# A change to a kernel

A Trainium2 kernel in Tile. Each change is traced through the code before it is run; then its result is given, and at the end why.

## The kernel

This version passes the check below. Lines that stand in the diff are not repeated here, as marked.

~~~python
from contextlib import ExitStack
import concourse.bass as bass
import concourse.tile as tile
from concourse import mybir
from concourse.masks import make_identity
from concourse._compat import with_exitstack
F32 = mybir.dt.float32
I32 = mybir.dt.int32
AF = mybir.ActivationFunctionType
ALU = mybir.AluOpType
AX = mybir.AxisListType
P = 128
EPS = 1e-5
@with_exitstack
# ... lines 15 to 129 stand in the diff
        nc.vector.tensor_scalar_mul(nmx, mx, -1.0)
        ex = prep.tile([P, 6], F32, name="ex")
        nc.scalar.activation(ex, aw, AF.Exp, bias=nmx)
        sm = prep.tile([P, 1], F32, name="sm")
# ... lines 134 to 269 stand in the diff
    from concourse.bass_utils import run_bass_kernel_spmd
    v = {k.removeprefix("L0_cond_"): np.asarray(t) for k, t in inputs.items()}
    B, S, D = v["x"].shape
    NJ = S // P
    def cols(t):
        return t.reshape(B, P, NJ).transpose(1, 0, 2).reshape(P, B * NJ)
    def rows(t):
        return t.reshape(B, P, NJ).transpose(0, 2, 1).reshape(B, S)
    lay = {
        "x": v["x"],
        "idx_pw": cols(v["itok_BxS_0_999"]),
        "idx_c": cols(v["itok_BxS_0_4"]),
        "idx_m": cols(v["mask_BxS_ik0"]),
        "rows_c": rows(v["itok_BxS_0_4"]),
        "rows_m": rows(v["mask_BxS_ik0"]),
        "memT": v["cond_512"].T,
        "noiT": v["cond_64"].T,
        "resT": v["fside_Bx32_0"].T,
        "pw": np.concatenate([v["pw_g"], v["pw_b"]], axis=1),
        "ct": np.concatenate([v["cp_g"], v["tm_g"]], axis=1),
        "ms_g": v["ms_g"],
        "cp_bT": v["cp_b"].T,
        "tm_bT": v["tm_b"].T,
        "ms_bT": v["ms_b"].T,
        "b1c": np.stack([v[n + "_b1"] for n in ("mem", "noi", "res", "int")])
        .reshape(4, D // P, P).transpose(2, 0, 1),
        "vecs": np.stack([v[n + k] for n in ("mem", "noi", "res", "int") for k in ("_b2", "_g", "_be")]),
        "aw": v["aw"],
    }
    for n in ("mem_W1", "mem_W2", "noi_W1", "noi_W2", "res_W1", "res_W2", "int_W1", "int_W2"):
        lay[n] = v[n]
    nc = bacc.Bacc("TRN2", target_bir_lowering=False, num_devices=1)
    arrays, aps = {}, {}
    for name, t in lay.items():
        t = np.ascontiguousarray(t)
        arrays[f"in_{name}"] = t
        aps[name] = nc.dram_tensor(f"in_{name}", t.shape, mybir.dt.from_np(t.dtype), kind="ExternalInput").ap()
    out = nc.dram_tensor("out_0", (B, S, D), F32, kind="ExternalOutput").ap()
    with tile.TileContext(nc) as tc:
        kernel_body(tc, aps, out)
    r = run_bass_kernel_spmd(nc, [arrays], core_ids=[0])
    return r.results[0]["out_0"]
~~~

## The check

Each version is built for the chip and then run in the instruction-level simulator with its race detector on. The run must end, and the outputs must be finite and agree with the reference within bounds. A version can fail by a data race, a semaphore race, a deadlock, NaN or inf, wrong values, a read of memory that it has not written, or a refusal by the build. The simulator fills memory that was never written with NaN and refuses most reads of bytes that still belong to an earlier tile. Tile gives a tile its slot at its first write; tiles of one tag take their slots in the order in which the code first writes them, while other ready work may be reordered; a deadlock over slots is found when the kernel is built.

## Change 1, to the kernel above

~~~diff
--- before.py
+++ after.py
@@ -15,115 +15,236 @@
 def kernel_body(ctx: ExitStack, tc: tile.TileContext, a: dict, out: bass.AP):
     nc = tc.nc
     B, S, D = a["x"].shape
+    NT = B * S
     NJ = S // P
     NC = D // P
-    MEM = a["memT"].shape[0]
-    NR5 = a["ct"].shape[0]
+    NW = NT // S
+    Q = 4
+    L = P // Q
+    NR5 = a["tm_bT"].shape[1]
     NR3 = a["ms_g"].shape[0]
     NR = NR5 + NR3
-    X, T, SC, H = range(4)
+    NG = NR5 * NR3
+    NB1 = NG * B
+    x_rows = a["x"].rearrange("b s d -> (b s) d")
+    out_rows = out.rearrange("b s d -> (b s) d")
     const = ctx.enter_context(tc.tile_pool(name="const", bufs=1))
     xp = ctx.enter_context(tc.tile_pool(name="xp", bufs=3))
+    catp = ctx.enter_context(tc.tile_pool(name="catp", bufs=1))
+    vp = ctx.enter_context(tc.tile_pool(name="vp", bufs=3))
     gp = ctx.enter_context(tc.tile_pool(name="gp", bufs=3))
+    xnp = ctx.enter_context(tc.tile_pool(name="xnp", bufs=2))
     small = ctx.enter_context(tc.tile_pool(name="small", bufs=4))
-    ps_t = ctx.enter_context(tc.tile_pool(name="ps_t", bufs=3, space=bass.MemoryType.PSUM))
-    ps_1 = ctx.enter_context(tc.tile_pool(name="ps_1", bufs=3, space=bass.MemoryType.PSUM))
-    ps_2 = ctx.enter_context(tc.tile_pool(name="ps_2", bufs=2, space=bass.MemoryType.PSUM))
-    idx_pw = const.tile([P, B * NJ], I32, name="idx_pw")
-    idx_c = const.tile([P, B * NJ], I32, name="idx_c")
-    idx_m = const.tile([P, B * NJ], I32, name="idx_m")
-    nc.sync.dma_start(idx_pw, a["idx_pw"])
-    nc.sync.dma_start(idx_c, a["idx_c"])
-    nc.sync.dma_start(idx_m, a["idx_m"])
+    ps_1 = ctx.enter_context(tc.tile_pool(name="ps_1", bufs=4, space=bass.MemoryType.PSUM))
+    ps_2 = ctx.enter_context(tc.tile_pool(name="ps_2", bufs=4, space=bass.MemoryType.PSUM))
+    dram = ctx.enter_context(tc.tile_pool(name="dram", bufs=1, space=bass.MemoryType.DRAM))
+    pair_w = dram.tile([NG * P, NC * D], F32, name="pair_w")
+    cp_rows = dram.tile([NR5, D], F32, name="cp_rows")
+    nc.sync.dma_start(cp_rows[:, :], a["ct"][:, :D])
+    rows_1 = dram.tile([NB1, D], F32, name="rows_1")
+    rows_2 = dram.tile([NB1 + (NG - 1) * P, D], F32, name="rows_2")
+    wx_ = const.tile([P, NC, D], F32, name="wx_")
+    wh_ = const.tile([P, NC, D], F32, name="wh_")
+    w2 = const.tile([P, NC, D], F32, name="w2")
+    rows = const.tile([P, 3, D], F32, name="rows")
     ident = const.tile([P, P], F32, name="ident")
     make_identity(nc, ident)
     mhalf = const.tile([P, NJ], F32, name="mhalf")
     nc.gpsimd.memset(mhalf, -0.5)
-    rowno = const.tile([NR, 1], F32, name="rowno")
-    nc.gpsimd.iota(rowno, [[0, 1]], base=0, channel_multiplier=1,
-                   allow_small_or_imprecise_dtypes=True)
-    back = const.tile([NR, 1], F32, name="back")
-    nc.vector.tensor_scalar(back, rowno, float(NR5), -float(NR5), ALU.is_ge, ALU.mult)
-    rowid = const.tile([NR, 1], F32, name="rowid")
-    nc.vector.tensor_add(rowid, rowno, back)
-    def load(b):
-        xb = xp.tile([P, NJ, D], F32, tag="xb", name=f"xb{b}")
-        nc.sync.dma_start(xb, a["x"][b].rearrange("(p j) d -> p j d", j=NJ))
-        ii = small.tile([NR, S], I32, tag="ii", name=f"ii{b}", bufs=2)
-        nc.sync.dma_start(ii[:NR5, :], a["rows_c"][b].partition_broadcast(NR5))
-        nc.sync.dma_start(ii[NR5:, :], a["rows_m"][b].partition_broadcast(NR3))
-        return xb, ii
-    def gather(dst, table, idx, i):
-        nc.gpsimd.indirect_dma_start(
-            dst, None, table, bass.IndirectOffsetOnAxis(ap=idx[:, i : i + 1], axis=0)
-        )
-    def gathers(b, j):
-        i = b * NJ + j
-        pw = gp.tile([P, 2 * D], F32, tag="pw", name=f"pw{i}")
-        gather(pw, a["pw"], idx_pw, i)
-        ct = gp.tile([P, 2 * D], F32, tag="ct", name=f"ct{i}")
-        gather(ct, a["ct"], idx_c, i)
-        ms = gp.tile([P, D], F32, tag="ms", name=f"ms{i}")
-        gather(ms, a["ms_g"], idx_m, i)
-        return pw, ct, ms
-    def norm_cols(srcs, n, p, tag):
-        st = small.tile([P, n, 6], F32, tag="st" + tag, name="st" + tag)
-        mv = small.tile([P, n, 2], F32, tag="mv" + tag, name="mv" + tag)
-        for k, s in enumerate(srcs):
-            nc.vector.bn_stats(st[:p, k, :], s)
-            nc.vector.bn_aggr(mv[:p, k, :], st[:p, k, :])
+    tok = const.tile([P, NJ, NW], I32, name="tok")
+    i_pw = const.tile([P, NJ, NW], I32, name="i_pw")
+    i_cp = const.tile([P, NJ, NW], I32, name="i_cp")
+    prim = const.tile([P, NJ, NW], F32, name="prim")
+    i_add = const.tile([P, Q, NW], I32, name="i_add")
+    i_w = const.tile([P, Q, NW], I32, name="i_w")
+    def gather(dst, table, idx):
+        nc.gpsimd.indirect_dma_start(dst, None, table, bass.IndirectOffsetOnAxis(ap=idx, axis=0))
+    def stats(mv, k, src, p, tag):
+        st = small.tile([P, 6], F32, tag="st", name="st" + tag, bufs=8)
+        nc.vector.bn_stats(st[:p], src)
+        nc.vector.bn_aggr(mv[:p, k, :], st[:p])
+    def inv_std(mv, n, p, tag):
         ve = small.tile([P, n], F32, tag="ve" + tag, name="ve" + tag)
         nc.vector.tensor_scalar_add(ve[:p], mv[:p, :, 1], EPS)
         rs = small.tile([P, n], F32, tag="rs" + tag, name="rs" + tag)
         nc.gpsimd.tensor_tensor(rs[:p], ve[:p], mhalf[:p, :n], ALU.pow)
-        return mv, rs
+        return rs
     def neg_mean(mv, rs, n, tag):
         nm = small.tile([P, n], F32, tag="nm" + tag, name="nm" + tag)
         nc.vector.scalar_tensor_tensor(nm, mv[:, :, 0], -1.0, rs, ALU.mult, ALU.mult)
         return nm
-    loaded = {0: load(0)}
-    gathered = {(0, 0): gathers(0, 0), (0, 1): gathers(0, 1)}
-    wm = const.tile([P, 4, NC, D], F32, name="wm")
-    w2 = const.tile([P, NC, D], F32, name="w2")
-    bt = const.tile([NR, D], F32, name="bt")
-    bb = const.tile([P, NC, B], F32, name="bb")
-    rows = const.tile([P, 3, D], F32, name="rows")
-    wx = const.tile([P, 6], F32, name="wx")
-    with tc.tile_pool(name="prep", bufs=2) as prep:
+    def rot_tile(blk, name):
+        return catp.tile([P, Q, NC, NJ, L], F32, tag=f"rot{blk}", name=name)
+    def turn(rot, j, src):
+        nc.vector.transpose(rot[:, :, :, j, :].rearrange("p q c t -> p c q t"),
+                            src.rearrange("p (c q t) -> p c q t", c=NC, q=Q))
+    def spread(rot, blk, name):
+        cat = catp.tile([P, Q, NC, P], F32, tag=f"cat{blk}", name=name)
+        for q in range(Q):
+            for g in range(Q):
+                nc.sync.dma_start(cat[q * L : (q + 1) * L, g].rearrange("p c t -> p (c t)"),
+                                  rot[g * L : (g + 1) * L, q].rearrange("p c j t -> p (c j t)"))
+        return cat
+    def gather_x(st):
+        w = st["w"]
+        st["xb"] = xb = xp.tile([P, NJ, D], F32, tag="xb", name=f"xb{w}")
+        for j in range(NJ):
+            gather(xb[:, j, :], x_rows, tok[:, j, w : w + 1])
+    def gather_h(st, j):
+        w = st["w"]
+        pw = gp.tile([P, 2 * D], F32, tag="pw", name=f"pw{w}_{j}")
+        gather(pw, a["pw"], i_pw[:, j, w : w + 1])
+        cp = gp.tile([P, D], F32, tag="cp", name=f"cp{w}_{j}")
+        gather(cp, cp_rows[:, :], i_cp[:, j, w : w + 1])
+        st["g", j] = pw, cp
+    def gather_w(st, g):
+        w = st["w"]
+        st["v", g] = v = vp.tile([P, NC, D], F32, tag="v", name=f"v{w}_{g}")
+        gather(v.rearrange("p c f -> p (c f)"), pair_w[:, :], i_w[:, g, w : w + 1])
+    def gather_add(st, g):
+        w = st["w"]
+        st["add", g] = t = gp.tile([P, D], F32, tag="add", name=f"add{w}_{g}", bufs=4)
+        gather(t, rows_2[:, :], i_add[:, g, w : w + 1])
+    def x_stats(st):
+        w = st["w"]
+        mv = small.tile([P, NJ, 2], F32, tag="mvx", name="mvx", bufs=2)
+        for j in range(NJ):
+            stats(mv, j, st["xb"][:, j, :], P, "x")
+        st["rs"] = inv_std(mv, NJ, P, "x")
+        st["nm"] = neg_mean(mv, st["rs"], NJ, "x")
+        for k in ("rs", "nm"):
+            st["m" + k] = m = small.tile([P, NJ], F32, tag="m" + k, name="m" + k)
+            nc.vector.tensor_mul(m, st[k], prim[:, :, w])
+    def norm(st, j, rs, nm, tag):
+        t = xnp.tile([P, D], F32, tag=tag, name=f"{tag}{st['w']}_{j}")
+        nc.scalar.activation(t, st["xb"][:, j, :], AF.Identity, bias=st[nm][:, j : j + 1],
+                             scale=st[rs][:, j : j + 1])
+        return t
+    def turn_x(st, j):
+        if j == 0:
+            st["rX"] = rot_tile("X", f"rX{st['w']}")
+        turn(st["rX"], j, st["xb"][:, j, :])
+    def turn_v(st, j):
+        if j == 0:
+            st["rV"] = rot_tile("V", f"rV{st['w']}")
+        turn(st["rV"], j, norm(st, j, "mrs", "mnm", "xm"))
+    def front_a(st, j):
+        pw, _ = st["g", j]
+        xn = norm(st, j, "rs", "nm", "xn")
+        nc.vector.tensor_mul(pw[:, :D], xn, pw[:, :D])
+        nc.vector.tensor_add(pw[:, :D], pw[:, :D], pw[:, D:])
+        mv = small.tile([P, 1, 2], F32, tag="mvh", name="mvh")
+        stats(mv, 0, pw[:, :D], P, "h")
+        st["hs", j] = mv, inv_std(mv, 1, P, "h")
+    def front_b(st, j):
+        if j == 0:
+            st["rH"] = rot_tile("H", f"rH{st['w']}")
+        pw, cp = st.pop(("g", j))
+        mv, rs = st.pop(("hs", j))
+        nm = neg_mean(mv, rs, 1, "h")
+        nc.scalar.activation(pw[:, :D], pw[:, :D], AF.Identity, bias=nm, scale=rs)
+        nc.vector.tensor_mul(pw[:, :D], pw[:, :D], cp)
+        turn(st["rH"], j, pw[:, :D])
+    def shift_x(st, j):
+        nc.gpsimd.tensor_add(st["xb"][:, j, :], st["xb"][:, j, :], rows[:, 2, :])
+    def layer1(st, blk, g):
+        if blk == "X":
+            st["p1", g] = ps_1.tile([P, D], F32, tag="p1", name=f"p1_{st['w']}_{g}")
+        wt = {"X": wx_, "V": st.get(("v", g)), "H": wh_}[blk]
+        for c in range(NC):
+            nc.tensor.matmul(st["p1", g], st["c" + blk][:, g, c, :], wt[:, c, :],
+                             start=(blk == "X" and c == 0), stop=(blk == "H" and c == NC - 1))
+    def hidden(st, g):
+        t = st["add", g]
+        nc.vector.tensor_add(t, st["p1", g], t)
+        nc.scalar.activation(t, t, AF.Silu)
+    def turn_z(st, g):
+        if g == 0:
+            st["rZ"] = rot_tile("Z", f"rZ{st['w']}")
+        turn(st["rZ"], g, st["add", g])
+    def layer2(st, j):
+        st["p2", j] = p2 = ps_2.tile([P, D], F32, tag="p2", name=f"p2_{st['w']}_{j}")
+        for c in range(NC):
+            nc.tensor.matmul(p2, st["cZ"][:, j, c, :], w2[:, c, :], start=(c == 0), stop=(c == NC - 1))
+    def last_a(st, j):
+        if j == 0:
+            st["mvy"] = small.tile([P, NJ, 2], F32, tag="mvy", name="mvy", bufs=2)
+            st["y"] = yp.tile([P, NJ, D], F32, tag="y", name=f"y{st['w']}")
+        y = st["y"][:, j, :]
+        nc.vector.tensor_add(y, st["p2", j], rows[:, 0, :])
+        stats(st["mvy"], j, y, P, "y")
+    def last_b(st, j):
+        if j == 0:
+            st["rsy"] = inv_std(st["mvy"], NJ, P, "y")
+        y = st["y"][:, j, :]
+        nc.vector.scalar_tensor_tensor(y, y, st["mvy"][:, j, 0:1], rows[:, 1, :], ALU.subtract, ALU.mult)
+        nc.vector.scalar_tensor_tensor(y, y, st["rsy"][:, j : j + 1], st["xb"][:, j, :], ALU.mult, ALU.add)
+    def put_out(st, j):
+        w = st["w"]
+        nc.gpsimd.indirect_dma_start(out_rows, bass.IndirectOffsetOnAxis(ap=tok[:, j, w : w + 1], axis=0),
+                                     st["y"][:, j, :], None)
+    yp = ctx.enter_context(tc.tile_pool(name="yp", bufs=1))
+    with tc.tile_pool(name="prep", bufs=1) as prep:
+        idx = prep.tile([P, 3, B * NJ], I32, name="idx")
+        for k, nm in enumerate(("idx_c", "idx_m", "idx_pw")):
+            nc.sync.dma_start(idx[:, k, :], a[nm])
         aw = prep.tile([P, 6], F32, name="aw")
         nc.scalar.dma_start(aw, a["aw"].partition_broadcast(P))
-        b1c = prep.tile([P, 4, NC], F32, name="b1c", bufs=1)
-        nc.scalar.dma_start(b1c, a["b1c"])
-        stT, w1s, w2s, w1x, rws = [], [], [], [], []
-        for s, nm in enumerate(("mem", "noi", "res")):
+        tg = gp.tile([P, D], F32, tag="cp", name="tg")[:NR]
+        nc.scalar.dma_start(tg[:NR5], a["ct"][:, D:])
+        nc.scalar.dma_start(tg[NR5:], a["ms_g"])
+        ws = yp.tile([P, NC, D], F32, tag="y", name="ws")
+        nc.sync.dma_start(ws, a["int_W1"][5 * D :].rearrange("(c p) n -> p c n", p=P))
+        wt = rot_tile("X", "wt").rearrange("p q c j t -> p q (c j t)")
+        nc.sync.dma_start(wt, a["int_W1"][D : 2 * D].rearrange("(c p) n -> p c n", p=P))
+        stT, w1s, w2s, w1x = [], [], [], []
+        wb = xp.tile([P, NJ, D], F32, tag="xb", name="w1s")
+        at = 0
+        for nm in ("mem", "noi", "res"):
             k = a[nm + "T"].shape[0]
             kk = min(k, P)
             n = k // kk
-            t = prep.tile([kk, n, B], F32, tag="stT", name="stT" + nm, bufs=3)
+            t = prep.tile([kk, n, B], F32, name="stT" + nm)
             nc.scalar.dma_start(t, a[nm + "T"].rearrange("(c p) b -> p c b", p=kk))
             stT.append(t)
-            t = prep.tile([kk, n, D], F32, tag="w1s", name="w1s" + nm)
+            t = wb[:kk, at : at + n, :]
+            at += n
             nc.scalar.dma_start(t, a[nm + "_W1"].rearrange("(c p) f -> p c f", p=kk))
             w1s.append(t)
-            t = prep.tile([P, NC, D], F32, tag="w2s", name="w2s" + nm)
-            nc.scalar.dma_start(t, a[nm + "_W2"].rearrange("(c p) f -> p c f", p=P))
+        b1c = prep.tile([P, 4, NC], F32, name="b1c")
+        nc.scalar.dma_start(b1c, a["b1c"])
+        for s, nm in enumerate(("mem", "noi", "res")):
+            t = w2 if s == 2 else rot_tile("HZ"[s], "w2s" + nm).rearrange("p q c j t -> p q (c j t)")
+            nc.sync.dma_start(t, a[nm + "_W2"].rearrange("(c p) f -> p c f", p=P))
             w2s.append(t)
-            t = prep.tile([B, 3, D], F32, tag="rws", name="rws" + nm)
-            nc.scalar.dma_start(t, a["vecs"][3 * s : 3 * s + 3].partition_broadcast(B))
-            rws.append(t)
-            t = prep.tile([P, NC, D], F32, tag="w1x", name="w1x" + nm)
-            nc.scalar.dma_start(
-                t, a["int_W1"][(2 + s) * D : (3 + s) * D].rearrange("(c p) f -> p c f", p=P))
+        for s in range(3):
+            t = catp.tile([P, Q, NC, P], F32, tag=f"cat{'XHZ'[s]}", name=f"w1x{s}").rearrange("p g c t -> p g (c t)")
+            nc.sync.dma_start(t, a["int_W1"][(2 + s) * D : (3 + s) * D].rearrange("(c p) n -> p c n", p=P))
             w1x.append(t)
-        for blk, src in ((T, 1), (SC, 5), (H, 0)):
-            nc.sync.dma_start(
-                wm[:, blk], a["int_W1"][src * D : (src + 1) * D].rearrange("(c p) f -> p c f", p=P))
-        tabs = prep.tile([P, 3, NC, NR], F32, name="tabs", bufs=1)
-        nc.vector.memset(tabs, 0.0)
+        nc.sync.dma_start(wh_, a["int_W1"][:D].rearrange("(c p) n -> p c n", p=P))
+        vr = gp.tile([P, D], F32, tag="cp", name="vr")[:9]
+        nc.scalar.dma_start(vr, a["vecs"][:9])
+        rb2 = xnp.tile([P, D], F32, tag="xm", name="rb2")
+        for s in range(3):
+            nc.scalar.dma_start(rb2[s * L : (s + 1) * L], a["vecs"][3 * s].partition_broadcast(L))
+        tabs = prep.tile([P, 3, NC, L], F32, name="tabs")
+        nc.gpsimd.memset(tabs, 0.0)
         for k, (nm, lo, hi) in enumerate((("tm_bT", 0, NR5), ("ms_bT", NR5, NR), ("cp_bT", 0, NR5))):
             nc.sync.dma_start(tabs[:, k, :, lo:hi], a[nm].rearrange("(c p) r -> p c r", p=P))
-        nc.sync.dma_start(w2, a["int_W2"].rearrange("(c p) f -> p c f", p=P))
         nc.sync.dma_start(rows, a["vecs"][9:12].partition_broadcast(P))
+        def iota(name, shape, pattern, base=0, step=0):
+            t = prep.tile([P] + shape, F32, name=name)
+            nc.gpsimd.iota(t, pattern, base=base, channel_multiplier=step, allow_small_or_imprecise_dtypes=True)
+            return t
+        i_grp = iota("i_grp", [NG], [[1, NG]])
+        i_col = iota("i_col", [P], [[1, P]])
+        i_row = iota("i_row", [1], [[0, 1]], step=1)
+        tri = prep.tile([P, P], F32, name="tri")
+        nc.vector.tensor_scalar(tri, i_col, i_row, None, ALU.is_gt)
+        ones = prep.tile([P, P], F32, name="ones")
+        nc.vector.memset(ones, 1.0)
+        nid = iota("nid", [B, NJ], [[S, B], [1, NJ]], step=NJ)
+        NQ = B * NJ
         mx = prep.tile([P, 1], F32, name="mx")
         nc.vector.tensor_reduce(mx, aw, AX.X, ALU.max)
         nmx = prep.tile([P, 1], F32, name="nmx")
@@ -134,136 +255,395 @@
         nc.vector.tensor_reduce(sm, ex, AX.X, ALU.add)
         rsm = prep.tile([P, 1], F32, name="rsm")
         nc.vector.reciprocal(rsm, sm)
+        wx = prep.tile([P, 6], F32, name="wx")
         nc.vector.tensor_scalar_mul(wx, ex, rsm)
-        for k in range(3):
-            w = wx[:, 2 + k : 3 + k]
-            if k == 0:
-                nc.vector.tensor_scalar_mul(wm[:, X], w1x[k], w)
+        cmp_ = prep.tile([P, 3, NQ], F32, name="cmp_")
+        nc.vector.tensor_copy(cmp_, idx)
+        grp = prep.tile([P, 1, NQ], F32, name="grp")
+        nc.vector.scalar_tensor_tensor(grp[:, 0, :], cmp_[:, 1, :], float(NR5), cmp_[:, 0, :], ALU.mult, ALU.add)
+        work = [vp.tile([P, NC, D], F32, tag="v", name=f"work{k}").rearrange("p c f -> p (c f)")[:, : NG * NQ]
+                for k in range(3)]
+        of_grp, run, tmp = work
+        def by_grp(t):
+            return t.rearrange("p (g q) -> p g q", g=NG)
+        nc.vector.tensor_tensor(by_grp(of_grp), grp.to_broadcast([P, NG, NQ]),
+                                i_grp.unsqueeze(2).to_broadcast([P, NG, NQ]), ALU.is_equal)
+        nc.vector.tensor_tensor_scan(run, of_grp, of_grp, 0.0, ALU.add, ALU.max)
+        upto = prep.tile([P, NG + 1], F32, name="upto")
+        nc.vector.memset(upto[:, :1], 0.0)
+        nc.vector.tensor_copy(upto[:, 1:], by_grp(run)[:, :, NQ - 1])
+        cnt = prep.tile([P, NG], F32, name="cnt")
+        nc.vector.tensor_sub(cnt, upto[:, 1:], upto[:, :NG])
+        pc = ps_2.tile([P, 2, NG], F32, tag="p2", name="pc")
+        nc.tensor.matmul(pc[:, 0, :], tri, cnt, start=True, stop=True)
+        nc.tensor.matmul(pc[:, 1, :], ones, cnt, start=True, stop=True)
+        tot = prep.tile([P, NG], F32, name="tot")
+        nc.vector.tensor_copy(tot, pc[:, 1, :])
+        ends = prep.tile([P, NG], F32, name="ends")
+        nc.vector.tensor_tensor_scan(ends, tot, tot, 0.0, ALU.add, ALU.max)
+        begs = prep.tile([P, NG], F32, name="begs")
+        nc.vector.tensor_sub(begs, ends, tot)
+        base = prep.tile([P, NG], F32, name="base")
+        nc.vector.tensor_sub(base, pc[:, 0, :], upto[:, :NG])
+        nc.vector.scalar_tensor_tensor(base, base, -1.0, begs, ALU.add, ALU.add)
+        nc.vector.tensor_tensor(by_grp(tmp), by_grp(run), base.unsqueeze(2).to_broadcast([P, NG, NQ]), ALU.add)
+        nc.vector.tensor_mul(tmp, tmp, of_grp)
+        pos = prep.tile([P, NQ], F32, name="pos")
+        nc.vector.tensor_reduce(pos, tmp.rearrange("p (g q) -> p q g", g=NG), AX.X, ALU.add)
+        def row_col(pos, n, tag):
+            pi = prep.tile([P, n], I32, name="pi" + tag)
+            nc.vector.tensor_copy(pi, pos)
+            t = prep.tile([P, 3, n], I32, name="rc" + tag)
+            nc.vector.tensor_scalar(t[:, 0], pi, P - 1, None, ALU.bitwise_and)
+            sh = (P * Q).bit_length() - 1
+            up = NW.bit_length() - 1
+            lo = P.bit_length() - 1
+            nc.vector.tensor_scalar(t[:, 1], pi, lo - up, (Q - 1) << up, ALU.logical_shift_right, ALU.bitwise_and)
+            nc.vector.tensor_scalar(t[:, 2], pi, sh, None, ALU.logical_shift_right)
+            f = prep.tile([P, 3, n], F32, name="rf" + tag)
+            nc.vector.tensor_copy(f, t)
+            nc.vector.tensor_add(f[:, 1], f[:, 1], f[:, 2])
+            return f[:, 0], f[:, 1]
+        prow, pcol = row_col(pos, NQ, "t")
+        h1 = prep.tile([P, NC, 3, L], F32, name="h1")
+        nc.gpsimd.memset(h1, 0.0)
+        for s in range(3):
+            n = stT[s].shape[1]
+            ph = ps_1.tile([P, NC, B], F32, tag="p1", name=f"ph{s}")
+            for c in range(NC):
+                for k in range(n):
+                    nc.tensor.matmul(ph[:, c, :], w1s[s][:, k, c * P : (c + 1) * P], stT[s][:, k, :],
+                                     start=(k == 0), stop=(k == n - 1))
+            for c in range(NC):
+                nc.scalar.activation(h1[:, c, s, :B], ph[:, c, :], AF.Silu, bias=b1c[:, s, c : c + 1])
+        pn = ps_2.tile([P, 2, NQ], F32, tag="p2", name="pn")
+        U = 4
+        for q0 in range(0, NQ, U):
+            oh = gp.tile([P, U, 2 * P], F32, tag="pw", name=f"oh{q0}")
+            for u in range(U):
+                q = q0 + u
+                nc.vector.tensor_scalar(oh[:, u, :P], i_col, prow[:, q : q + 1], None, ALU.is_equal)
+                nc.vector.tensor_scalar(oh[:, u, P : P + NQ], i_col[:, :NQ], pcol[:, q : q + 1],
+                                        nid.rearrange("p b j -> p (b j)")[:, q : q + 1], ALU.is_equal, ALU.mult)
+                nc.gpsimd.tensor_scalar(oh[:, u, P + NQ :], i_col[:, :NQ], pcol[:, q : q + 1],
+                                        cmp_[:, 2, q : q + 1], ALU.is_equal, ALU.mult)
+                nc.tensor.matmul(pn.rearrange("p v q -> p (v q)"), oh[:, u, :P], oh[:, u, P:],
+                                 start=(q == 0), stop=(q == NQ - 1))
+        at_n = prep.tile([P, 2, Q, NW], F32, name="at_n")
+        nc.vector.tensor_copy(at_n.rearrange("p v g w -> p v (g w)"), pn)
+        def swap(dst, src, n):
+            for g in range(Q):
+                for j in range(NJ):
+                    nc.tensor.matmul(dst[g * L : (g + 1) * L, j], ident[:, j * L : (j + 1) * L], src[:, g],
+                                     start=True, stop=True)
+        pf = ps_2.tile([P, NJ, 2, NW], F32, tag="p2", name="pf")
+        swap(pf, at_n.rearrange("p v g w -> p g v w"), 2 * NW)
+        nc.vector.tensor_copy(tok, pf[:, :, 0, :])
+        nc.vector.tensor_copy(i_pw, pf[:, :, 1, :])
+        def pair_at(t, name):
+            g = prep.tile([P, Q * NW], F32, name=name)
+            nc.vector.tensor_scalar(g, t, ends[:, 0:1], None, ALU.is_ge)
+            for k in range(1, NG - 1):
+                nc.vector.scalar_tensor_tensor(g, t, ends[:, k : k + 1], g, ALU.is_ge, ALU.add)
+            return g
+        def at_f(name, step):
+            t = prep.tile([P, NJ, NW], F32, name=name)
+            for g in range(Q):
+                nc.gpsimd.iota(t[g * L : (g + 1) * L], [[L * step, NJ], [S, NW]], base=g * P,
+                               channel_multiplier=step, allow_small_or_imprecise_dtypes=True)
+            return t.rearrange("p j w -> p (j w)")
+        bpos = prep.tile([P, NG], F32, name="bpos")
+        nc.vector.tensor_scalar_min(bpos, begs, float(NT - 1))
+        _, bcol = row_col(bpos, NG, "b")
+        NX = 4 * Q
+        e_of = work[0][:, : NG * NQ].rearrange("p (g q) -> p g q", g=NG)
+        nc.vector.tensor_tensor(e_of, i_col[:, :NQ].unsqueeze(1).to_broadcast([P, NG, NQ]),
+                                bcol.unsqueeze(2).to_broadcast([P, NG, NQ]), ALU.is_equal)
+        nc.vector.tensor_mul(e_of, e_of, at_n[:, 0].rearrange("p g w -> p (g w)").unsqueeze(1)
+                             .to_broadcast([P, NG, NQ]))
+        n_x = prep.tile([P, NX // Q, Q], F32, name="n_x")
+        nc.vector.memset(n_x, 0.0)
+        nc.vector.tensor_reduce(n_x.rearrange("p e g -> p (e g)")[:, :NG], e_of, AX.X, ALU.add)
+        px = ps_2.tile([P, NJ, NX // Q], F32, tag="p2", name="px")
+        swap(px, n_x.rearrange("p e g -> p g e"), NX // Q)
+        tok_x = prep.tile([P, NJ, NX // Q], I32, name="tok_x")
+        nc.vector.tensor_copy(tok_x, px)
+        def batch_of(src, n, tag):
+            i = prep.tile([P, n], I32, name="bi" + tag)
+            nc.vector.tensor_copy(i, src)
+            nc.vector.tensor_scalar(i, i, S.bit_length() - 1, None, ALU.logical_shift_right)
+            f = prep.tile([P, n], F32, name="bf" + tag)
+            nc.vector.tensor_copy(f, i)
+            return f
+        bx = batch_of(n_x.rearrange("p e g -> p (e g)"), NX, "x")
+        i_addx = prep.tile([P, NX], I32, name="i_addx")
+        nc.vector.scalar_tensor_tensor(i_addx[:, :NG], i_grp, float(B), bx[:, :NG], ALU.mult, ALU.add)
+        g_f = pair_at(at_f("s_f", 1), "g_f")
+        g0_f = pair_at(at_f("s0_f", 0), "g0_f")
+        nc.vector.tensor_tensor(prim.rearrange("p j w -> p (j w)"), g_f, g0_f, ALU.is_equal)
+        m_f = prep.tile([P, Q * NW], F32, name="m_f")
+        nc.vector.tensor_scalar(m_f, g_f, float(NR5), None, ALU.is_ge)
+        for k in range(2, NR3):
+            nc.vector.scalar_tensor_tensor(m_f, g_f, float(k * NR5), m_f, ALU.is_ge, ALU.add)
+        nc.vector.scalar_tensor_tensor(i_cp.rearrange("p j w -> p (j w)"), m_f, -float(NR5), g_f, ALU.mult, ALU.add)
+        s_n = iota("s_n", [Q, NW], [[P, Q], [S, NW]], step=1).rearrange("p g w -> p (g w)")
+        s0_n = iota("s0_n", [Q, NW], [[P, Q], [S, NW]]).rearrange("p g w -> p (g w)")
+        g_n = pair_at(s_n, "g_n")
+        g0_n = pair_at(s0_n, "g0_n")
+        nc.vector.tensor_scalar(i_w.rearrange("p g w -> p (g w)"), g0_n, float(P), i_row, ALU.mult, ALU.add)
+        b_n = batch_of(at_n[:, 0].rearrange("p g w -> p (g w)"), Q * NW, "n")
+        own = prep.tile([P, Q * NW], F32, name="own")
+        nc.vector.tensor_scalar(own, g_n, float(P), i_row, ALU.mult, ALU.add)
+        nc.vector.tensor_scalar_add(own, own, float(NB1 - P))
+        com = prep.tile([P, Q * NW], F32, name="com")
+        nc.vector.scalar_tensor_tensor(com, g_n, float(B), b_n, ALU.mult, ALU.add)
+        nc.vector.tensor_sub(com, com, own)
+        nc.vector.tensor_tensor(g0_n, g_n, g0_n, ALU.is_equal)
+        nc.vector.tensor_mul(com, com, g0_n)
+        nc.vector.tensor_add(i_add.rearrange("p g w -> p (g w)"), com, own)
+        sel = prep.tile([P, L], F32, name="sel")
+        nc.vector.tensor_add(sel, ident[:, :L], ident[:, L : 2 * L])
+        nc.vector.tensor_add(sel, sel, ident[:, 2 * L : 3 * L])
+        nc.vector.tensor_add(sel, sel, ident[:, 3 * L :])
+        hs = ps_1.tile([P, D], F32, tag="p1", name="hs")
+        for s in range(3):
+            po = ps_1.tile([P, D], F32, tag="p1", name=f"po{s}")
+            for c in range(NC):
+                nc.tensor.matmul(po[c * L : (c + 1) * L], h1[:, c, s, :], w2s[s][:, c, :], start=True, stop=True)
+            ev = xnp.tile([P, D], F32, tag="xn", name=f"ev{s}")
+            nc.scalar.copy(ev, po)
+            nc.tensor.matmul(hs[s * L : (s + 1) * L], sel, ev, start=True, stop=True)
+        NS = 3 * L
+        nc.sync.dma_start(w2, a["int_W2"].rearrange("(c p) f -> p c f", p=P))
+        hr = rb2[:NS]
+        nc.vector.tensor_add(hr, hs[:NS], rb2[:NS])
+        mv = small.tile([P, 1, 2], F32, tag="mvc", name="mvc")
+        stats(mv, 0, hr, NS, "c")
+        rs = inv_std(mv, 1, NS, "c")
+        nc.vector.tensor_scalar(hr, hr, mv[:NS, 0, 0:1], rs[:NS], ALU.subtract, ALU.mult)
+        pv = ps_1.tile([P, NC, 3, 3], F32, tag="p1", name="pv")
+        for c in range(NC):
+            nc.tensor.transpose(pv[:, c].rearrange("p s v -> p (s v)"), vr[:, c * P : (c + 1) * P], ident[:9, :9])
+        gb = prep.tile([P, NC, 3, 3], F32, name="gb")
+        for s in range(3):
+            nc.vector.tensor_scalar_mul(gb[:, :, s], pv[:, :, s], wx[:, 2 + s : 3 + s])
+        pg = ps_1.tile([P, NC, NR], F32, tag="p1", name="pg")
+        for c in range(NC):
+            nc.tensor.transpose(pg[:, c], tg[:, c * P : (c + 1) * P], ident[:NR, :NR])
+        sc = prep.tile([P, NC, NR], F32, name="sc")
+        nc.vector.tensor_scalar_mul(sc[:, :, :NR5], pg[:, :, :NR5], wx[:, 1:2])
+        nc.vector.tensor_scalar_mul(sc[:, :, NR5:], pg[:, :, NR5:], wx[:, 5:6])
+        pt = ps_1.tile([P, NC, 3, L], F32, tag="p1", name="pt")
+        for c in range(NC):
+            nc.tensor.transpose(pt[:, c].rearrange("p s b -> p (s b)"), hr[:, c * P : (c + 1) * P], ident[:NS, :NS])
+        hTc = prep.tile([P, NC, 3, L], F32, name="hTc")
+        nc.vector.tensor_mul(hTc, pt, gb[:, :, :, 1:2].to_broadcast([P, NC, 3, L]))
+        nc.vector.tensor_add(hTc, hTc, gb[:, :, :, 2:3].to_broadcast([P, NC, 3, L]))
+        pb = ps_1.tile([P, D], F32, tag="p1", name="pb")
+        for s in range(3):
+            for c in range(NC):
+                nc.tensor.matmul(pb[c * L : (c + 1) * L], hTc[:, c, s, :], w1x[s][:, c, :],
+                                 start=(s == 0), stop=(s == 2))
+        nc.scalar.mul(wh_, wh_, wx[:, 0:1])
+        nc.vector.tensor_scalar_mul(tabs[:, 0], tabs[:, 0], wx[:, 1:2])
+        nc.vector.tensor_scalar_mul(tabs[:, 1], tabs[:, 1], wx[:, 5:6])
+        pbt = ps_1.tile([P, D], F32, tag="p1", name="pbt")
+        for k, m in enumerate((wt, ws, wh_)):
+            for c in range(NC):
+                nc.tensor.matmul(pbt[c * L : (c + 1) * L], tabs[:, k, c, :], m[:, c, :],
+                                 start=(k == 0), stop=(k == 2))
+        br = xnp.tile([P, D], F32, tag="xn", name="br")
+        nc.scalar.copy(br, pb)
+        br2 = xnp.tile([P, D], F32, tag="xn", name="br2")
+        nc.scalar.copy(br2, pbt)
+        inq = prep.tile([P, 1], F32, name="inq")
+        for q in range(Q):
+            nc.gpsimd.iota(inq[q * L : (q + 1) * L], [[0, 1]], base=0, channel_multiplier=1,
+                           allow_small_or_imprecise_dtypes=True)
+        pick = prep.tile([P, 2, NB1], F32, name="pick")
+        cc = prep.tile([P, NR3, NR5, B], F32, name="cc")
+        flat = cc.rearrange("p m c b -> p (m c b)")
+        nc.gpsimd.iota(cc, [[0, NR3], [0, NR5], [1, B]], base=0, channel_multiplier=0,
+                       allow_small_or_imprecise_dtypes=True)
+        nc.vector.tensor_scalar(pick[:, 0], flat, inq, None, ALU.is_equal)
+        nc.gpsimd.iota(cc, [[0, NR3], [1, NR5], [0, B]], base=0, channel_multiplier=0,
+                       allow_small_or_imprecise_dtypes=True)
+        nc.vector.tensor_scalar(pick[:, 1], flat, inq, None, ALU.is_equal)
+        nc.gpsimd.iota(cc, [[1, NR3], [0, NR5], [0, B]], base=NR5, channel_multiplier=0,
+                       allow_small_or_imprecise_dtypes=True)
+        nc.vector.scalar_tensor_tensor(pick[:, 1], flat, inq, pick[:, 1], ALU.is_equal, ALU.add)
+        HB = NB1 // 2
+        b1r = gp.tile([P, D], F32, tag="add", name="b1r", bufs=4)[:, : NC * HB].rearrange("p (c n) -> p c n", c=NC)
+        nc.vector.tensor_copy(b1r, b1c[:, 3, :].unsqueeze(2).to_broadcast([P, NC, HB]))
+        for h in range(2):
+            pr = ps_1.tile([P, D], F32, tag="p1", name=f"pr{h}")[:HB]
+            nc.tensor.matmul(pr, pick[:, 0, h * HB : (h + 1) * HB], br, start=True, stop=False)
+            nc.tensor.matmul(pr, pick[:, 1, h * HB : (h + 1) * HB], br2, start=False, stop=False)
+            for c in range(NC):
+                nc.tensor.matmul(pr[:, c * P : (c + 1) * P], b1r[:, c, :], ident,
+                                 start=False, stop=(c == NC - 1))
+            t = gp.tile([P, D], F32, tag="add", name=f"rows{h}", bufs=4)[:HB]
+            nc.scalar.copy(t, pr)
+            nc.sync.dma_start(rows_1[h * HB : (h + 1) * HB, :], t)
+            nc.sync.dma_start(rows_2[h * HB : (h + 1) * HB, :], t)
+        nc.scalar.mul(wx_, w1x[0], wx[:, 2:3])
+        nc.vector.scalar_tensor_tensor(wx_, w1x[1], wx[:, 3:4], wx_, ALU.mult, ALU.add)
+        nc.vector.scalar_tensor_tensor(wx_, w1x[2], wx[:, 4:5], wx_, ALU.mult, ALU.add)
+        bm = rot_tile("Z", "bm").rearrange("p q c j t -> p q (c j t)")
+        def pair(m, c):
+            if c == 0:
+                for k in range(NC):
+                    nc.scalar.activation(bm[:, k], ws[:, k], AF.Identity, scale=sc[:, k, NR5 + m : NR5 + m + 1])
+            g = m * NR5 + c
+            v = vp.tile([P, NC, D], F32, tag="v", name=f"pair{g}")
+            for k in range(NC):
+                nc.vector.scalar_tensor_tensor(v[:, k], wt[:, k], sc[:, k, c : c + 1], bm[:, k], ALU.mult, ALU.add)
+            nc.sync.dma_start(pair_w[g * P : (g + 1) * P, :], v.rearrange("p c f -> p (c f)"))
+            return v
+        for e in range(NX // Q):
+            st = {"w": f"e{e}"}
+            st["xb"] = xb = xp.tile([P, NJ, D], F32, tag="xb", name=f"xbe{e}")
+            for j in range(NJ):
+                gather(xb[:, j, :], x_rows, tok_x[:, j, e : e + 1])
+            mv = small.tile([P, NJ, 2], F32, tag="mvx", name="mvx", bufs=2)
+            for j in range(NJ):
+                stats(mv, j, xb[:, j, :], P, "x")
+            st["mrs"] = inv_std(mv, NJ, P, "x")
+            st["mnm"] = neg_mean(mv, st["mrs"], NJ, "x")
+            for j in range(NJ):
+                turn_v(st, j)
+            st["cV"] = spread(st["rV"], "V", f"cVe{e}")
+            for g in range(Q):
+                k = e * Q + g
+                if k == NG:
+                    break
+                v = pair(k // NR5, k % NR5)
+                if k == 0:
+                    continue
+                pe = ps_2.tile([P, D], F32, tag="p2", name=f"pe{k}")
+                for c in range(NC):
+                    nc.tensor.matmul(pe, st["cV"][:, g, c, :], v[:, c, :], start=(c == 0), stop=(c == NC - 1))
+                t = gp.tile([P, D], F32, tag="add", name=f"adde{k}", bufs=4)
+                gather(t, rows_1[:, :], i_addx[:, k : k + 1])
+                nc.vector.tensor_add(t, pe, t)
+                nc.sync.dma_start(rows_2[NB1 + (k - 1) * P : NB1 + k * P, :], t)
+    st = {"w": 0}
+    gather_x(st)
+    x_stats(st)
+    for j in range(NJ):
+        turn_x(st, j)
+        turn_v(st, j)
+    st["cX"] = spread(st["rX"], "X", "cX0")
+    st["cV"] = spread(st["rV"], "V", "cV0")
+    for j in range(3):
+        gather_h(st, j)
+    for g in range(3):
+        gather_w(st, g)
+    for j in range(NJ):
+        front_a(st, j)
+        front_b(st, j)
+        if j == 0:
+            gather_h(st, 3)
+    st["cH"] = spread(st["rH"], "H", "cH0")
+    nx = {"w": 1}
+    gather_x(nx)
+    for j in range(3):
+        gather_h(nx, j)
+    def finish_hidden(st, k):
+        if 0 <= k < 4:
+            hidden(st, k)
+        if 1 <= k < 5:
+            turn_z(st, k - 1)
+        if k == 4:
+            st["cZ"] = spread(st["rZ"], "Z", f"cZ{st['w']}")
+    prev = None
+    for w in range(NW):
+        nn = {"w": w + 2} if w + 2 < NW else None
+        for s in range(16):
+            blk, g = divmod(s, 4)
+            if blk == 0:
+                layer1(st, "X", g)
+            elif blk == 1:
+                layer1(st, "V", g)
+            elif blk == 2:
+                if prev is not None:
+                    layer2(prev, g)
             else:
-                nc.vector.scalar_tensor_tensor(wm[:, X], w1x[k], w, wm[:, X], ALU.mult, ALU.add)
-        for blk, src in ((T, 1), (SC, 5), (H, 0)):
-            nc.scalar.mul(wm[:, blk], wm[:, blk], wx[:, src : src + 1])
-        for s in range(3):
-            kk, n = stT[s].shape[0], stT[s].shape[1]
-            h1 = prep.tile([P, NC, B], F32, tag="h1", name=f"h1_{s}")
-            for c in range(NC):
-                ph = ps_t.tile([P, B], F32, tag="tp", name=f"ph{s}{c}")
-                for k in range(n):
-                    nc.tensor.matmul(ph, w1s[s][:, k, c * P : (c + 1) * P], stT[s][:, k, :],
-                                     start=(k == 0), stop=(k == n - 1))
-                nc.scalar.activation(h1[:, c, :], ph, AF.Silu, bias=b1c[:, s, c : c + 1])
-            po = ps_2.tile([B, D], F32, tag="p2", name=f"po{s}")
-            for c in range(NC):
-                nc.tensor.matmul(po, h1[:, c, :], w2s[s][:, c, :], start=(c == 0), stop=(c == NC - 1))
-            hr = prep.tile([B, D], F32, tag="hr", name=f"hr{s}")
-            nc.vector.tensor_add(hr, po, rws[s][:, 0, :])
-            mv, rs = norm_cols([hr], 1, B, "y")
-            nc.vector.tensor_scalar(hr, hr, mv[:B, 0, 0:1], rs[:B], ALU.subtract, ALU.mult)
-            nc.vector.tensor_mul(hr, hr, rws[s][:, 1, :])
-            nc.vector.tensor_add(hr, hr, rws[s][:, 2, :])
-            nc.vector.tensor_scalar_mul(hr, hr, wx[:B, 2 + s : 3 + s])
-            pt = ps_t.tile([P, NC, B], F32, tag="tp", name=f"pt{s}")
-            for c in range(NC):
-                nc.tensor.transpose(pt[:, c, :], hr[:, c * P : (c + 1) * P], ident[:B, :B])
-            hT = prep.tile([P, NC, B], F32, tag="hTc", name=f"hTc{s}")
-            nc.vector.tensor_copy(hT, pt)
-            for c in range(NC):
-                pb = ps_1.tile([P, B], F32, tag="p1", name=f"pb{s}{c}")
-                for k in range(NC):
-                    nc.tensor.matmul(pb, w1x[s][:, k, c * P : (c + 1) * P], hT[:, k, :],
-                                     start=(k == 0), stop=(k == NC - 1))
-                if s == 0:
-                    nc.vector.tensor_scalar_add(bb[:, c, :], pb, b1c[:, 3, c : c + 1])
-                else:
-                    nc.vector.tensor_add(bb[:, c, :], bb[:, c, :], pb)
-        pbt = ps_2.tile([NR, D], F32, tag="p2", name="pbt")
-        for k, blk in enumerate((T, SC, H)):
-            for c in range(NC):
-                nc.tensor.matmul(pbt, tabs[:, k, c, :], wm[:, blk, c, :],
-                                 start=(k == 0 and c == 0), stop=(k == 2 and c == NC - 1))
-        nc.vector.tensor_copy(bt, pbt)
-    wp = ctx.enter_context(tc.tile_pool(name="wp", bufs=2))
-    def begin(b):
-        xb, ii = loaded.pop(b)
-        mv, rs = norm_cols([xb[:, j, :] for j in range(NJ)], NJ, P, "x")
-        nm = neg_mean(mv, rs, NJ, "x")
-        oh = wp.tile([NR, S], F32, tag="oh", name=f"oh{b}")
-        nc.vector.tensor_scalar(oh, ii, rowid, None, ALU.is_equal)
-        cat = [wp.tile([P, NC, S], F32, tag=f"cat{k}", name=f"cat{k}_{b}") for k in range(4)]
-        return dict(b=b, xb=xb, rs=rs, nm=nm, oh=oh, cat=cat)
-    def turn(st, blk, j, src, eng):
-        tp = ps_t.tile([P, NC, P], F32, tag="tp", name=f"tp{st['b']}_{j}_{blk}")
-        for c in range(NC):
-            nc.tensor.transpose(tp[:, c, :], src[:, c * P : (c + 1) * P], ident)
-        dst = st["cat"][blk][:, :, j * P : (j + 1) * P]
-        if eng is nc.scalar:
-            nc.scalar.copy(dst, tp)
-        else:
-            nc.vector.tensor_copy(dst, tp)
-    def front(st, j):
-        b, xb = st["b"], st["xb"]
-        pw, ct, ms = gathered.pop((b, j))
-        turn(st, X, j, xb[:, j, :], nc.scalar)
-        xn = wp.tile([P, D], F32, tag="xn", name=f"xn{b}_{j}")
-        nc.scalar.activation(xn, xb[:, j, :], AF.Identity,
-                             bias=st["nm"][:, j : j + 1], scale=st["rs"][:, j : j + 1])
-        nc.vector.tensor_mul(ct[:, D:], xn, ct[:, D:])
-        turn(st, T, j, ct[:, D:], nc.scalar)
-        nc.gpsimd.tensor_mul(ms, xn, ms)
-        turn(st, SC, j, ms, nc.vector)
-        nc.vector.tensor_mul(pw[:, :D], xn, pw[:, :D])
-        nc.vector.tensor_add(pw[:, :D], pw[:, :D], pw[:, D:])
-        mv, rs = norm_cols([pw[:, :D]], 1, P, "h")
-        nm = neg_mean(mv, rs, 1, "h")
-        nc.scalar.activation(pw[:, :D], pw[:, :D], AF.Identity, bias=nm, scale=rs)
-        nc.vector.tensor_mul(pw[:, :D], pw[:, :D], ct[:, :D])
-        turn(st, H, j, pw[:, :D], nc.vector)
-        nc.gpsimd.tensor_add(xb[:, j, :], xb[:, j, :], rows[:, 2, :])
-    def layer1(st, c):
-        b, cat = st["b"], st["cat"]
-        cs = slice(c * P, (c + 1) * P)
-        p1 = ps_1.tile([P, S], F32, tag="p1", name=f"p1_{b}_{c}")
-        nc.tensor.matmul(p1, bt[:, cs], st["oh"], start=True, stop=False)
-        for blk in range(4):
-            for k in range(NC):
-                nc.tensor.matmul(p1, wm[:, blk, k, cs], cat[blk][:, k, :], start=False,
-                                 stop=(blk == 3 and k == NC - 1))
-        hT = wp.tile([P, S], F32, tag="hT", name=f"hT{b}_{c}", bufs=6)
-        nc.scalar.activation(hT, p1, AF.Silu, bias=bb[:, c, b : b + 1])
-        return hT
-    def layer2(st, hTs, j):
-        b, xb = st["b"], st["xb"]
-        p2 = ps_2.tile([P, D], F32, tag="p2", name=f"p2_{b}_{j}")
-        for c in range(NC):
-            nc.tensor.matmul(p2, hTs[c][:, j * P : (j + 1) * P], w2[:, c, :],
-                             start=(c == 0), stop=(c == NC - 1))
-        y = wp.tile([P, D], F32, tag="y", name=f"y{b}_{j}", bufs=3)
-        nc.vector.tensor_add(y, p2, rows[:, 0, :])
-        mv, rs = norm_cols([y], 1, P, "y")
+                layer1(st, "H", g)
+            if prev is not None and s < 2:
+                finish_hidden(prev, s + 3)
+            if s >= 13:
+                finish_hidden(st, s - 13)
+            if prev is not None:
+                if 9 <= s < 13:
+                    last_a(prev, s - 9)
+                elif s >= 13:
+                    last_b(prev, s - 13)
+                if s >= 14:
+                    put_out(prev, s - 14)
+            if s == 0 and w >= 2:
+                last_b(older, 3)
+                put_out(older, 2)
+                put_out(older, 3)
+            if s == 5:
+                gather_w(st, 3)
+            elif s in (6, 7, 8) and nx is not None:
+                gather_w(nx, s - 6)
+            if 9 <= s < 13:
+                gather_add(st, s - 9)
+            if nx is not None:
+                if s == 1 and w > 0:
+                    gather_x(nx)
+                elif s == 2:
+                    x_stats(nx)
+                elif s == 3:
+                    for j in range(NJ):
+                        turn_x(nx, j)
+                elif s == 4:
+                    nx["cX"] = spread(nx["rX"], "X", f"cX{w + 1}")
+                    turn_v(nx, 0)
+                    turn_v(nx, 1)
+                elif s == 5:
+                    turn_v(nx, 2)
+                    turn_v(nx, 3)
+                    front_a(nx, 0)
+                elif s == 6:
+                    front_a(nx, 1)
+                    front_b(nx, 0)
+                    gather_h(nx, 3)
+                elif s in (7, 8):
+                    front_a(nx, s - 5)
+                    front_b(nx, s - 6)
+                    if nn is not None:
+                        gather_h(nn, s - 7)
+                    if s == 8:
+                        nx["cV"] = spread(nx["rV"], "V", f"cV{w + 1}")
+                elif s == 9:
+                    front_b(nx, 3)
+                    if nn is not None:
+                        gather_h(nn, 2)
+            if s >= 10 and s < 14:
+                shift_x(st, s - 10)
+            if s == 15 and nx is not None:
+                nx["cH"] = spread(nx["rH"], "H", f"cH{w + 1}")
+        older, prev, st, nx = prev, st, nx, nn
+    last_b(older, 3)
+    put_out(older, 2)
+    put_out(older, 3)
+    finish_hidden(prev, 3)
+    finish_hidden(prev, 4)
+    for j in range(NJ):
+        layer2(prev, j)
+    prev["y"] = yp.tile([P, NJ, D], F32, tag="y", name="y_last")
+    for j in range(NJ):
+        y = prev["y"][:, j, :]
+        nc.vector.tensor_add(y, prev["p2", j], rows[:, 0, :])
+        mv = small.tile([P, 1, 2], F32, tag="mvh", name="mvl")
+        stats(mv, 0, y, P, "y")
+        rs = inv_std(mv, 1, P, "h")
         nc.vector.scalar_tensor_tensor(y, y, mv[:, 0, 0:1], rows[:, 1, :], ALU.subtract, ALU.mult)
-        nc.vector.scalar_tensor_tensor(y, y, rs, xb[:, j, :], ALU.mult, ALU.add)
-        nc.scalar.dma_start(out[b].rearrange("(p j) d -> p j d", j=NJ)[:, j, :], y)
-    def ahead(b, j):
-        i = b * NJ + j + 2
-        if i < B * NJ:
-            gathered[divmod(i, NJ)] = gathers(*divmod(i, NJ))
-        if j == 0 and b + 1 < B:
-            loaded[b + 1] = load(b + 1)
-    st = begin(0)
-    for j in range(NJ):
-        ahead(0, j)
-        front(st, j)
-    for b in range(B):
-        nxt = begin(b + 1) if b + 1 < B else None
-        hTs = []
-        for c in range(NC):
-            hTs.append(layer1(st, c))
-            if nxt is not None and c < NJ:
-                ahead(b + 1, c)
-                front(nxt, c)
-        for j in range(NJ):
-            layer2(st, hTs, j)
-        st = nxt
+        nc.vector.scalar_tensor_tensor(y, y, rs, prev["xb"][:, j, :], ALU.mult, ALU.add)
+        put_out(prev, j)
 def kernel(**inputs):
     import numpy as np
     import concourse.bacc as bacc
~~~

### Trace

1. The hunks, in order.
   - Pools: `ps_t` goes. `ps_1` and `ps_2` get 4 buffers each. `catp`, `vp`, `xnp`, `yp` and a DRAM pool (`pair_w`, `cp_rows`, `rows_1`, `rows_2`) are added.
   - Helpers: gathers by sorted token, VectorE transposes into `rot*`, DMA spreads into `cat*`, two layers, and a scatter to `out_rows`.
   - Prep: weights are staged in tiles of tags `xb`, `y`, `rot*`, `cat*` and `cp`. Tokens are sorted by the pair (c, m), and pair weights and additive rows go to DRAM.
   - Main loop: 16 slots per window, with prefetch of the next windows and a tail for the last.

2. Shapes.
   - `rot_tile(...)` is `[P, 4, NC, NJ, 32]`, read as `p q (c j t)` and filled from `(c p) n -> p c n`. With `wt[:, c, :]` then multiplied into the D-wide `pbt`, this forces NC = 4, D = 512 and NC·NJ·32 = 512, so NJ = 4 and S = 512.
   - `oh[:, u, P + NQ :]` is as wide as `i_col[:, :NQ]`, so 128 − NQ = NQ. Hence NQ = 64, B = 16, NW = 16.
   - With five and three table rows NG = 15, NB1 = 240, HB = 120.

3. PSUM space. Two tags with 4 buffers each make 8 banks. `p1` and `p2` are `[P, 512]` fp32, one bank each, so the budget is exactly met.

4. SBUF bytes per partition, padded to 32.
   - const: 3×8192 + 6144 + 512 + 32 + 6×256 = 32800. xp 24576. catp 8×8192 = 65536. vp 24576. gp 12288 + 6144 + 8192 = 26624. xnp 8192. yp 8192.
   - small: `st` 256, `mvx` and `mvy` 128, fourteen tags at 128 = 1792, so 2176. Subtotal 192672.
   - prep: early inputs through `tabs` 2784; iotas, `tri`, `ones`, `nid` 1888; softmax 192; `cmp_`, `grp` 1024; counts 384; `pos` and its row/column tiles 2048; `h1`, `at_n` 2048; f-side 1024; b-side 512; the next five small tiles 320; n-side with `m_f` 2304; `sel`, `gb`, `sc`, `hTc` 1952; `inq`, `pick`, `cc` 2912. Sum 19392.
   - Total 212064 against about 212992 (about 208 KiB, the usable figure the Trainium skill gives in "SBUF — State Buffer"). It fits with 928 bytes left.

5. Staging of first-layer condition weights. The lines are `wb = xp.tile([P, NJ, D], F32, tag="xb", name="w1s")` and, per condition, `t = wb[:kk, at : at + n, :]` then `at += n`. Does the middle dimension hold all three?
   - NJ is 4 by step 2.
   - `"memT": v["cond_512"].T` has 512 rows by its name. Then kk = 128, n = 4, the slice is `wb[:128, 0:4]` and `at` becomes 4. This fills the tile.
   - `noi` comes from `cond_64`: kk = 64, n = 1, slice `wb[:64, 4:5]`. Index 4 lies past a dimension of 4.
   - `res` comes from `fside_Bx32_0`: kk = 32, n = 1, slice `wb[:32, 5:6]`, also outside.
   - Six places are needed and four exist. A clamped slice would be empty and not match the source `[64, 1, 512]`; a checked slice is refused.
   - One doubt remains: the width is read from the input's name. With 256 rows the sum would be 2+1+1 = 4 and fit.

6. Sort indices. `row_col` takes `pos & 127` as row and `(pos >> 3) & 48`, which is 16·g, plus `pos >> 9` as column. For pos 700: row 60, g = 1, w = 1, column 17; 512 + 128 + 60 = 700. The swap puts row j·32+t of block g on partition g·32+t, and `at_f` starts each quadrant at `g * P` with step 32 in j, so both agree.

7. PSUM accumulation. In `pbt` the outer loop is k and the four c groups interleave. Each writes `pbt[c * L : (c + 1) * L]`, its own 32-partition quadrant. The clear at `start` covers only written quadrants (the Trainium skill, "PSUM — Partial Sum Buffer"), so no sum is lost. `pb` has the same form, and the c groups of `ph` run one after another. In `pr` a single start precedes all partial columns.

8. Rows for shared blocks. `rows_2` has 240 + 14·128 = 2032 rows. For g = 14 and row 127, `own` is 14·128 + 127 + 112 = 2031, the last row. The k = 1 store begins at 240, matching g = 1, row 0. Every row read is written earlier by `rows{h}` or `adde{k}`.

9. Slots in the loop.
   - `xb` has 3 buffers: at s = 1 of window w, windows w and w−1 are live, while w−2 ends with `last_b(older, 3)` at s = 0.
   - `y` has 1 buffer: `put_out(older, 3)` at s = 0 precedes the next first write at s = 9.
   - `add` has 4 buffers, and `turn_z(prev, 3)` at s = 1 comes before the gathers at s = 9.
   - `pw` has 3 buffers: `gather_h(nx, 3)` follows `front_b(nx, 0)`. No cycle appears.

10. Operands. `hidden` and `last_a` read one PSUM tensor each. Integer shifts pair only with `bitwise_and`. GpSimd touches SBUF only, and the column-tiled outputs start at 0, 32, 64 and 96.

11. Weighing. Sorting, accumulation, slots and space close, the last by 928 bytes. What stays open is `wb[:kk, at : at + n, :]`: under the dimensions the names give, it asks for places 4 and 5 of a dimension of 4 while the kernel is being built, before any instruction runs. The forecast is a refusal by the build, with real doubt because the 512 is taken from a name.

Verdict before the run: the build refuses it (chance of passing: 42 in 100).

### Result

The version passed the check. It also gave the right result on a Trainium2 chip.

## Why change 1 passed

A near version was refused by the build:

~~~text
ValueError: Not enough space for pool "prep" with 28.6875 kb per partition, max_allocated=0 in MemoryType.SB. There was 13.6875 kb per partition left
  Pool allocated at kernel.py:185
  line 687, in kernel: kernel_body(tc, aps, out)
~~~

From that version to this one (the hunks that bear on the fault; 2 others are left out):

~~~diff
--- before.py
+++ after.py
@@ -40,6 +40,8 @@
     dram = ctx.enter_context(tc.tile_pool(name="dram", bufs=1, space=bass.MemoryType.DRAM))
     pair_w = dram.tile([NG * P, NC * D], F32, name="pair_w")
+    cp_rows = dram.tile([NR5, D], F32, name="cp_rows")
+    nc.sync.dma_start(cp_rows[:, :], a["ct"][:, :D])
     rows_1 = dram.tile([NB1, D], F32, name="rows_1")
-    rows_2 = dram.tile([NB1 + NG * P, D], F32, name="rows_2")
+    rows_2 = dram.tile([NB1 + (NG - 1) * P, D], F32, name="rows_2")
     wx_ = const.tile([P, NC, D], F32, name="wx_")
     wh_ = const.tile([P, NC, D], F32, name="wh_")
@@ -93,6 +95,6 @@
         pw = gp.tile([P, 2 * D], F32, tag="pw", name=f"pw{w}_{j}")
         gather(pw, a["pw"], i_pw[:, j, w : w + 1])
-        cp = gp.tile([P, 2 * D], F32, tag="cp", name=f"cp{w}_{j}")
-        gather(cp, a["ct"], i_cp[:, j, w : w + 1])
+        cp = gp.tile([P, D], F32, tag="cp", name=f"cp{w}_{j}")
+        gather(cp, cp_rows[:, :], i_cp[:, j, w : w + 1])
         st["g", j] = pw, cp
     def gather_w(st, g):
@@ -142,5 +144,5 @@
         nm = neg_mean(mv, rs, 1, "h")
         nc.scalar.activation(pw[:, :D], pw[:, :D], AF.Identity, bias=nm, scale=rs)
-        nc.vector.tensor_mul(pw[:, :D], pw[:, :D], cp[:, :D])
+        nc.vector.tensor_mul(pw[:, :D], pw[:, :D], cp)
         turn(st["rH"], j, pw[:, :D])
     def shift_x(st, j):
@@ -189,5 +191,5 @@
         aw = prep.tile([P, 6], F32, name="aw")
         nc.scalar.dma_start(aw, a["aw"].partition_broadcast(P))
-        tg = gp.tile([P, 2 * D], F32, tag="cp", name="tg")[:NR, :D]
+        tg = gp.tile([P, D], F32, tag="cp", name="tg")[:NR]
         nc.scalar.dma_start(tg[:NR5], a["ct"][:, D:])
         nc.scalar.dma_start(tg[NR5:], a["ms_g"])
@@ -221,5 +223,5 @@
             w1x.append(t)
         nc.sync.dma_start(wh_, a["int_W1"][:D].rearrange("(c p) n -> p c n", p=P))
-        vr = gp.tile([P, 2 * D], F32, tag="cp", name="vr")[:9, :D]
+        vr = gp.tile([P, D], F32, tag="cp", name="vr")[:9]
         nc.scalar.dma_start(vr, a["vecs"][:9])
         rb2 = xnp.tile([P, D], F32, tag="xm", name="rb2")
@@ -472,5 +474,5 @@
         nc.vector.scalar_tensor_tensor(pick[:, 1], flat, inq, pick[:, 1], ALU.is_equal, ALU.add)
         HB = NB1 // 2
-        b1r = prep.tile([P, NC, HB], F32, name="b1r")
+        b1r = gp.tile([P, D], F32, tag="add", name="b1r", bufs=4)[:, : NC * HB].rearrange("p (c n) -> p c n", c=NC)
         nc.vector.tensor_copy(b1r, b1c[:, 3, :].unsqueeze(2).to_broadcast([P, NC, HB]))
         for h in range(2):
@@ -488,5 +490,5 @@
         nc.vector.scalar_tensor_tensor(wx_, w1x[1], wx[:, 3:4], wx_, ALU.mult, ALU.add)
         nc.vector.scalar_tensor_tensor(wx_, w1x[2], wx[:, 4:5], wx_, ALU.mult, ALU.add)
-        bm = prep.tile([P, NC, D], F32, name="bm")
+        bm = rot_tile("Z", "bm").rearrange("p q c j t -> p q (c j t)")
         def pair(m, c):
             if c == 0:
~~~

The likeliest place to break was SBUF space when pool `prep` opens. The rule comes from the message: the pool's whole need must fit in what earlier pools leave. The near version needed 28.6875 KB and had 13.6875 KB.

Three edits close that 15 KB gap. The gathered tile became `cp = gp.tile([P, D], F32, tag="cp", ...)`, fed from `cp_rows`, and `tg` and `vr` shrank with it. With D = 512 and three slots this frees 3 × 2048 = 6144 bytes, so 19.6875 KB are left. `bm` moved to `rot_tile("Z", "bm")`, saving 8 KB of `prep`, and `b1r` moved into tag `add`, saving 4 × 120 × 4 = 1920 bytes. The need falls to 18.8125 KB, and 0.875 KB (896 bytes) remain.

The borrowed slots are free by then. Slot `rotZ` last held `w2snoi`, read by the `po` matmuls before `bm` is written. Tag `add` has four slots, and `b1r` with the two `rows{h}` tiles takes three. Narrowing `cp` loses nothing, because `front_b` needs only the first half of `ct`, which `cp_rows` holds.

The trace in hindsight. Step 5 went wrong. It took `v["cond_512"]` to be 512 wide from its name and concluded that "Six places are needed and four exist". No printed line gives that width. What is printed, `t = wb[:kk, at : at + n, :]` with NJ = 4, yields only a condition: the three values of n must sum to at most 4. The step itself noted that 256 rows would fit; the run makes such a width likely, though no shape was printed. The verdict should not have rested on an unseen shape.

Step 4 reached the real risk and the right answer, but its figures are slightly off. From the message and the diff, `prep` takes 19264 bytes rather than 19392, and 20160 rather than 20320 are available, so 896 remain instead of 928. The 128 bytes in `prep` match the tile `stTmem`: it takes 256 bytes with n = 4 and 128 with n = 2. So step 4's 2784 rested on the same unseen 512, and the message's figure fits 256 rows. The printed lines do not say where the 160 bytes lie. Steps 8 and 9 did not check the borrowed `rotZ` and `add` slots for `bm` and `b1r`.

To carry over. When staging buffers are moved into slots of other pools to save SBUF, add up the remaining pool in bytes and check that each borrowed slot's last reader precedes the new write. Do not derive a refusal from a dimension that only an input's name suggests.
